# A change to a kernel

A Trainium2 kernel in raw Bass. Each change is traced through the code before it is run; then its result is given, and at the end why.

## The inputs

From the reference program:

~~~python
kernel_name = 'mk_seq_postln_d4_jaxref_r8_fc1d3a'
~~~

The reference program's inputs, by name, type and shape:

~~~text
L0_attn_x: float32 [4, 512, 128]
L0_attn_w_qkv: float32 [128, 384]
L0_attn_ln_w: float32 [128]
L0_attn_w_proj: float32 [128, 128]
L0_ffn_router_weight: float32 [16, 128]
L0_ffn_e_bias: float32 [16]
L0_ffn_gate_w: float32 [16, 64, 128]
L0_ffn_up_w: float32 [16, 64, 128]
L0_ffn_down_w: float32 [16, 128, 64]
L0_ffn_sh_gate_w: float32 [128, 128]
L0_ffn_sh_up_w: float32 [128, 128]
L0_ffn_sh_down_w: float32 [128, 128]
L1_attn_Wq: float32 [24, 128]
L1_attn_Wk: float32 [24, 128]
L1_attn_Wv: float32 [128, 128]
L1_attn_Wo: float32 [128, 128]
L1_attn_scale: float32 []
L1_ffn_w_g: float32 [128, 8]
L1_ffn_c_fc: float32 [8, 128, 512]
L1_ffn_c_proj: float32 [8, 512, 128]
L2_attn_w_aq: float32 [128, 8, 128]
L2_attn_w_ak: float32 [128, 8, 128]
L2_attn_w_av: float32 [128, 8, 128]
L2_attn_w_ao: float32 [8, 128, 128]
L2_ffn_positions: int32 [128]
L2_ffn_theta: float32 [32]
L2_ffn_gamma1: float32 [128]
L2_ffn_gamma2: float32 [128]
L2_ffn_q_w: float32 [128, 1024]
L2_ffn_q_b: float32 [1024]
L2_ffn_k_w: float32 [128, 1024]
L2_ffn_k_b: float32 [1024]
L2_ffn_v_w: float32 [128, 1024]
L2_ffn_v_b: float32 [1024]
L2_ffn_o_w: float32 [1024, 128]
L2_ffn_o_b: float32 [128]
L2_ffn_router_w: float32 [128, 31]
L2_ffn_router_b: float32 [31]
L2_ffn_sh_w1: float32 [128, 128]
L2_ffn_sh_b1: float32 [128]
L2_ffn_sh_w2: float32 [128, 128]
L2_ffn_sh_b2: float32 [128]
L2_ffn_re_w1: float32 [31, 128, 128]
L2_ffn_re_b1: float32 [31, 128]
L2_ffn_re_w2: float32 [31, 128, 128]
L2_ffn_re_b2: float32 [31, 128]
L3_attn_W_in: float32 [512, 128]
L3_attn_conv_w: float32 [256, 1, 4]
L3_attn_conv_b: float32 [256]
L3_attn_W_gates: float32 [512, 256]
L3_attn_b_gates: float32 [512]
L3_attn_forget_base: float32 [256]
L3_attn_W_out: float32 [128, 256]
L3_attn_gamma1: float32 [128]
L3_attn_gamma2: float32 [128]
L3_attn_W_grow: float32 [512, 128]
L3_attn_W_shrink: float32 [128, 256]
L3_ffn_task_ids: int32 [4]
L3_ffn_gw1: float32 [128, 256]
L3_ffn_gb1: float32 [256]
L3_ffn_gw2: float32 [256, 8]
L3_ffn_gb2: float32 [8]
L3_ffn_We1: float32 [8, 128, 256]
L3_ffn_be1: float32 [8, 256]
L3_ffn_We2: float32 [8, 256, 128]
L3_ffn_be2: float32 [8, 128]
L3_ffn_Ws1: float32 [128, 256]
L3_ffn_bs1: float32 [256]
L3_ffn_Ws2: float32 [256, 128]
L3_ffn_bs2: float32 [128]
~~~

## The kernel

This version passes the check below. Parts that the changes do not touch are left out, as marked.

~~~python
from contextlib import ExitStack
import numpy as np
import concourse.bass as bass
from concourse import mybir
F32 = mybir.dt.float32
BF16 = mybir.dt.bfloat16
U32 = mybir.dt.uint32
F32R = mybir.dt.float32r
ACT = mybir.ActivationFunctionType
ALU = mybir.AluOpType
AX = mybir.AxisListType
P = 128
B = 4
T = 512
N = B * T
NT = N // P
QT = T // P
NEG = -1.0e30
EXPERTS = 8
CAPACITY = int(2 * 1.25 * N / EXPERTS)
# ... lines 21 to 23 left out
def cols(c, n=T):
    return bass.ds(c * n, n)
class Stage:
    def __init__(self, core, name):
        self.core, self.nc, self.name = core, core.nc, name
# ... lines 29 to 36 left out
    def sb(self, name, shape, dtype=F32):
        return self.ctx.enter_context(self.nc.sbuf_tensor(f"{self.name}_{name}", shape, dtype))
    def sem(self, name):
        self.sems.append(self.nc.alloc_semaphore(f"{self.name}_{name}"))
        return self.sems[-1]
class Steps:
    def __init__(self, engine, sem, base=0):
        self.engine, self.sem, self.base, self.n = engine, sem, base, 0
# ... lines 45 to 49 left out
    def sync(self, sp):
        pass
    def tensor_early(self, pe):
        pass
    def tensor(self, pe, out_ready):
        pass
    def scalar(self, act):
        pass
    def vector(self, dve, b):
        pass
class Core:
    def __init__(self, nc, ctx, dram):
        self.nc, self.dram = nc, dram
        self.spent = []
        def sb(name, shape, dtype=F32):
            return ctx.enter_context(nc.sbuf_tensor(name, shape, dtype))
        self.x = sb("x_fm", [P, N])
        self.sum = sb("sum_fm", [P, N])
        self.psum = ctx.enter_context(nc.psum_tensor("psum", [P, 8, T], F32))
        self.ident = sb("ident", [P, P])
# ... lines 70 to 74 left out
        self.maskb = sb("maskb", [P, P], BF16)
# ... lines 76 to 79 left out
    core.spent = []
def keep_busy(core, pe, bank, n):
    for _ in range(n):
        core.nc.tensor.matmul(core.psum[:, bank, 0:T // 2], core.mean_w[:], core.rope_tables[:, 0, 0:T // 2], start=True, stop=True)
# ... lines 84 to 90 left out
    tables, scale = core.rope_tables, 64 ** -0.5
# ... lines 92 to 98 left out
        ident_loaded, angles_loaded, consts_loaded, tiles_ready, reduced, sin_ready, dve_step = (st.sem(n) for n in (
            "ident_loaded", "angles_loaded", "consts_loaded", "tiles_ready", "reduced", "sin_ready", "dve_step"))
# ... lines 101 to 118 left out
            def _(pe):
                pe.wait_ge(ident_loaded, 16)
                for b in range(B):
                    pe.wait_ge(x_loaded[b], 16)
                    for q in range(QT):
                        last = nc.tensor.transpose(core.psum[:, b, q * P:(q + 1) * P], xt[:, b * QT + q, :], core.ident[:])
                    last.then_inc(tiles_ready, 1)
            @block.scalar
            def _(act):
                for b in range(B):
                    act.wait_ge(tiles_ready, b + 1)
                    nc.scalar.activation(core.x[:, cols(b)], core.psum[:, b, :], ACT.Copy)
                act.wait_ge(reduced, 1)
                nc.scalar.activation(sin, ang[:], ACT.Sin).then_inc(sin_ready, 1)
                nc.scalar.activation(sin_h[:], ang[:], ACT.Sin, scale=0.5).then_inc(sin_ready, 1)
# ... lines 134 to 155 left out
        self.core, self.nc, self.src, self.dst, self.center, self.eps_col, self.gamma, self.src_ready = core, core.nc, src, dst, center, eps_col, gamma, src_ready
# ... lines 157 to 162 left out
    def wait(self, engine, b):
        engine.wait_ge(self.out_ready, b + 1)
# ... lines 165 to 177 left out
        to = self.sq[:, b % 2, :]
# ... lines 179 to 201 left out
    def __init__(self, core, first, second=None, ahead=None):
        self.core, self.first, self.second, self.ahead = core, first, second, ahead or Ahead()
        self.last = second or first
        self.wait = self.last.wait
    def sync(self, sp):
        self.ahead.sync(sp)
    def gpsimd(self, pool):
        if self.second is not None:
            for b in range(B):
                self.second.square(pool, self.core.nc.gpsimd, b)
# ... lines 212 to 259 left out
        head = Head(core, Norm(core, st, name, src, dst, center=True, eps_col=0), ahead=ahead)
        with core.nc.Block() as block:
            @block.sync
            def _(sp):
                head.sync(sp)
            @block.tensor
            def _(pe):
                head.tensor(pe)
            @block.scalar
            def _(act):
                head.scalar(act)
            @block.vector
            def _(dve):
                head.vector(dve)
class StoreFront(Ahead):
    def __init__(self, core, st):
        self.core = core
# ... lines 277 to 280 left out
        nc, core = self.core.nc, self.core
# ... lines 282 to 291 left out
    def vector(self, dve, b):
        if b >= 1:
            self.copy(dve, b - 1)
        if b == B - 1:
            self.copy(dve, b)
    def sync(self, sp):
        for b in range(B):
            sp.wait_ge(self.tiles_out, b + 1)
            sp.dma_start(self.out[:, b * QT:(b + 1) * QT, :], self.xt[:, b * QT:(b + 1) * QT, :]).then_inc(self.stored, 16)
        sp.wait_ge(self.stored, 16 * B)
# ... lines 302 to 312 left out
    def sync(self, sp):
        sp.dma_start(self.wqkv[:], self.dram["l0_wqkv"]).then_inc(self.loaded, 16)
        sp.dma_start(self.wmask[:], self.dram["c_wmask"]).then_inc(self.loaded, 16)
        sp.dma_start(self.vecs[:, 0:1], self.dram["l0_lnw"]).then_inc(self.loaded, 16)
        sp.dma_start(self.vecs[:, 1:5], self.dram["c_headmask"]).then_inc(self.loaded, 16)
        sp.dma_start(self.wproj[:], self.dram["l0_wproj"]).then_inc(self.loaded, 16)
def window_attention(core):
    nc, dram = core.nc, core.dram
    G, HG, W = 4, 4, 4
    L = 32
# ... lines 323 to 337 left out
        p_t = st.sb("p_t", [P, G, QT * HG * L])
# ... lines 339 to 499 left out
                def transpose(c, g):
                    dve.wait_ge(p_ready, G * c + g + 1)
                    nc.vector.transpose(p_t[:, g, :], p_sb[:, g, :]).then_inc(pt_ready, 1)
# ... lines 503 to 539 left out
SENT = -3.0e38
HIT = 3.0e38
PLACES = 4
# ... lines 543 to 546 left out
        self.core, self.x, self.resid = core, x, resid
        self.act_func, self.n_slots, self.ring, self.tiles, self.glu = act_func, n_slots, ring, tiles, glu
# ... lines 549 to 556 left out
        self.w_hi, self.w_lo = (st.sb(f"w_{n}", [P, ring, w_cols], F32R) for n in ("hi", "lo"))
        self.x_hi, self.x_lo = (st.sb(f"x_{n}", [P, N], F32R) for n in ("hi", "lo"))
        self.acc = [core.psum[:, 4 + b, :] for b in range(B)]
        self.w_loaded = [st.sem(f"w{r}_loaded") for r in range(ring)]
        self.x_rounded, self.w_rounded, self.w_split = (st.sem(n) for n in ("x_rounded", "w_rounded", "w_split"))
# ... lines 562 to 571 left out
    def round_x(self, act, head):
        for b in range(B):
            head.wait(act, b)
            self.core.nc.scalar.activation(self.x_hi[:, cols(b)], self.x[:, cols(b)], ACT.Copy).then_inc(self.x_rounded, 1)
# ... lines 576 to 587 left out
    up, tiles, ring, glu, n_slots = ex.up, ex.tiles, ex.ring, ex.glu, ex.n_slots
# ... lines 589 to 597 left out
        hi, lo = (st.sb(n, [P, PLACES, T], F32R) for n in ("hi", "lo"))
# ... lines 599 to 727 left out
                    return {} if ex.b1 is None else {"bias": ex.b1[:, s * tiles + t:s * tiles + t + 1]}
# ... lines 729 to 807 left out
        self.core, self.ex, self.x, self.n_experts = core, ex, x, n_experts
        self.KT = 2 if hid_dram is not None else 1
        self.rw = st.sb("rw", [P, self.KT, n_experts])
        self.bias = st.sb("bias", [P, n_experts])
# ... lines 812 to 825 left out
    def sync(self, sp):
        for to, of in self.loads:
            sp.dma_start(to, of).then_inc(self.loaded, 16)
        for s in range(self.ex.ring):
            self.ex.load_weights(sp, s)
    def tensor(self, pe, out_ready):
        if self.hw is None:
            pe.wait_ge(self.loaded, 16 * len(self.loads))
            for b in range(B):
                pe.wait_ge(out_ready, b + 1)
                for t in range(b * QT, (b + 1) * QT):
                    last = self.core.nc.tensor.matmul(self.logits[:, t, :], self.x[:, t * P:(t + 1) * P], self.rw[:, 0, :], start=True, stop=True)
            last.then_inc(self.logits_ready, 1)
# ... lines 839 to 841 left out
    rw, bias, logits, loaded, logits_ready, loads = front.rw, front.bias, front.logits, front.loaded, front.logits_ready, front.loads
# ... lines 843 to 845 left out
        scores = st.sb("scores", [P, NT, E])
# ... lines 847 to 849 left out
        mask = st.sb("mask", [P, NT, E])
# ... lines 851 to 870 left out
            def _(sp):
                head.sync(sp)
            @block.gpsimd
            def _(pool):
                for s in range(ex.ring):
                    ex.split_weights(pool, s)
                ex.split_x(pool)
# ... lines 878 to 1032 left out
    return Norm(core, st, name, core.sum, core.x, center=True, eps_col=0, **places)
# ... lines 1034 to 1039 left out
        front = RouterFront(core, st, ex, x=core.x, w_dram=d["l0_router"], n_experts=16, bias_dram=d["l0_ebias"], table=([P, 2, 16], d["c_tri"]))
        head = Head(core, layer_norm(core, st, "n0a"), ahead=front)
# ... lines 1042 to 1045 left out
        self.core = core
# ... lines 1047 to 1051 left out
        self.w1_hi, self.w1_lo = (st.sb(f"w1_{n}", [P, EXPERTS, T], F32R) for n in ("hi", "lo"))
# ... lines 1053 to 1060 left out
        for to, name in ((self.rw, "l1_router"), (self.counts, "c_counts"), (self.slot_base, "c_slotbase"), (self.home, "c_home")):
# ... lines 1062 to 1072 left out
    def tensor(self, pe, out_ready):
        pe.wait_ge(self.consts_loaded, 4 * 16)
        for b in range(B):
            pe.wait_ge(out_ready, b + 1)
            for t in range(b * QT, (b + 1) * QT):
                last = self.core.nc.tensor.matmul(self.logits[:, t, :], self.core.x[:, t * P:(t + 1) * P], self.rw[:], start=True, stop=True)
        last.then_inc(self.logits_ready, 1)
def capacity_router(core, front, head, rows, slots, chosen):
    nc = core.nc
    E = EXPERTS
# ... lines 1083 to 1094 left out
            def _(sp):
                head.sync(sp)
            @block.gpsimd
            def _(pool):
                pool.wait_ge(front.consts_loaded, 4 * 16)
                nc.gpsimd.tensor_copy(rows[:, :, :, P:P + 1].bitcast(U32), front.home[:].unsqueeze(3))
                for b in range(B):
                    pool.wait_ge(first_rows, b + 1)
                    tiles = slice(b * QT, (b + 1) * QT)
                    nc.gpsimd.tensor_copy(rows[:, tiles, 1, 0:P], rows[:, tiles, 0, 0:P])
# ... lines 1105 to 1167 left out
def capacity_experts(core, front, rows, slots, chosen, w1_hi, w1_lo):
    nc, dram = core.nc, core.dram
    E = EXPERTS
    J = CAPACITY // P
    HALF = 3
# ... lines 1173 to 1178 left out
        x_hi, x_lo = (st.sb(f"x_{n}", [P, 2, CAPACITY], F32R) for n in ("hi", "lo"))
# ... lines 1180 to 1183 left out
        (sent_first, sent, turned, x_rounded, x_split, hid_psum, hid_ready, out_psum, out_ready, returned, joined) = (st.sem(n) for n in (
            "sent_first", "sent", "turned", "x_rounded", "x_split", "hid_psum", "hid_ready", "out_psum", "out_ready", "returned", "joined"))
        (all_rounded, all_split, shares_ready, weight_ready, weight_psum, weight_copied, all_hid_psum, all_hid_ready, all_out_psum, weighed, added) = (
            st.sem(n) for n in ("all_rounded", "all_split", "shares_ready", "weight_ready", "weight_psum", "weight_copied", "all_hid_psum",
                                "all_hid_ready", "all_out_psum", "weighed", "added"))
# ... lines 1189 to 1324 left out
                def round_x(i):
                    for c in range(2):
                        act.wait_ge(turned, 2 * i + c + 1)
                        nc.scalar.activation(x_hi[:, i % 2, bass.ds(firsts[c], widths[c])], x_bank[c], ACT.Copy).then_inc(x_rounded, 1)
# ... lines 1329 to 1420 left out
        front = RouterFront(core, st, ex, x=core.x, w_dram=d["l3_router"], n_experts=8, bias_dram=d["l3_rbias"], hid_dram=d["l3_gw1"],
                            hid_bias_dram=d["l3_gb1"], more_loads=[(b1[:], d["l3_b1"]), (b2[:], d["l3_b2"])])
        head = Head(core, layer_norm(core, st, "n3a"), ahead=front)
        router(core, "r3", "softmax_top", front, head, top=2, gates_t=gt, ex=ex)
        experts(core, "e3", ex)
def rope_attention(core, name, front, head, *, x, heads):
    nc = core.nc
    G = 8
    NU = B * G
    RING = 5
    AHEAD = 2
    biased = front.v_bias is not None
    w, w_loaded, tables, tables_loaded, v_bias, o_bias = front.w, front.w_loaded, front.tables, front.tables_loaded, front.v_bias, front.o_bias
    merged = heads == 1
    dv = P // heads
    half = dv // 2
    halves = [(lo, lo + half if lo // half % 2 == 0 else lo - half) for lo in range(0, P, half)]
    order = (3, 0, 2, 1)
    per_unit = QT * heads
    n_items = NU * per_unit
    steps = NU * QT
    qk_cols = P + 1 if biased else P
    v_at, o_at = 2 * qk_cols, 2 * qk_cols + P
    copy_on_dve = [(j % 2 == 0 if heads == 2 else order[j % QT] in (3, 0)) for j in range(n_items)]
# ... lines 1445 to 1448 left out
    with Stage(core, name) as st:
        raw, swapped, rot = (st.sb(n, [P, 2, T]) for n in ("raw", "swapped", "rot"))
        qs, ks = (st.sb(n, [P, 3, T]) for n in "qk")
        vs = st.sb("v", [P, 4, QT, P])
        wvo = st.sb("wvo", [P, G, P]) if merged else None
        w_hi, w_lo = (st.sb(f"w_{n}", [P, G, 2, P], F32R) for n in ("hi", "lo"))
        x_hi, x_lo = (st.sb(f"x_{n}", [P, N], F32R) for n in ("hi", "lo"))
        w_rounded, w_split, x_rounded, x_split = (st.sem(n) for n in ("w_rounded", "w_split", "x_rounded", "x_split"))
        mask = st.sb("mask", [P, T])
        probs = st.sb("probs", [P, 4, T])
        p_t = st.sb("p_t", [P, 2, heads, QT, T])
        nmax = st.sb("nmax", [P, 8])
        rsum, rinv = (st.sb(n, [P, 2, QT, heads]) for n in ("rsum", "rinv"))
        rinv_wide, r_sb = (st.sb(n, [P, T]) for n in ("rinv_wide", "r_sb"))
        y = st.sb("y", [P, 2, T])
        swap_loaded = [st.sem(f"{n}_swapped") for n in "qk"]
        raw_ready = [st.sem(f"{n}_raw_ready") for n in "qk"]
        cos_ready = [st.sem(f"{n}_cos_ready") for n in "qk"]
# ... lines 1467 to 1471 left out
        mask_zeroed, mask_set = st.sem("mask_zeroed"), st.sem("mask_set")
        ring = [core.psum[:, k, :] for k in range(RING)]
        misc = [core.psum[:, RING + k, :] for k in range(2)]
# ... lines 1475 to 1477 left out
        with nc.Block() as block:
# ... lines 1479 to 1518 left out
            def _(pe):
                def project_q(V):
# ... lines 1521 to 1534 left out
                def project_k(V):
# ... lines 1536 to 1550 left out
                def prepare():
# ... lines 1552 to 1562 left out
                def scores(K):
# ... lines 1564 to 1575 left out
                def transpose(K, h):
                    j, q = K * heads + h, order[K % QT]
                    pe.wait_ge(probs_ready, j + 1)
                    for k in range(q + 1):
                        last = nc.tensor.transpose(ring[j % RING][:, k * P:(k + 1) * P], probs[:, j % 4, k * P:(k + 1) * P], core.ident[:])
                    last.then_inc(pt_psum, 1)
                def values(U, key_tiles):
# ... lines 1583 to 1617 left out
                def between(U, slot):
# ... lines 1619 to 1662 left out
            def _(act):
                def unrotated(V, j):
# ... lines 1665 to 1669 left out
                    at = (j + 1) * qk_cols - 1
                    bias = {"bias": w[:, g, at:at + 1]} if biased else {}
                    nc.scalar.activation(raw[:, j, :], misc[j], ACT.Identity, **bias).then_inc(raw_ready[j], 1)
                def exponential(K):
# ... lines 1674 to 1676 left out
                    for j, h in step_items(K):
# ... lines 1678 to 1680 left out
                        nc.scalar.activation(probs[:, j % 4, 0:(q + 1) * P], ring[j % RING][:, 0:(q + 1) * P], ACT.Exp, scale=-1.0,
                                             bias=nmax[:, j % 8:j % 8 + 1], accum_out=rsum[:, U % 2, q, h:h + 1]).then_inc(probs_ready, 1)
                def copy_t(K):
# ... lines 1684 to 1696 left out
                def round_w(g):
                    act.wait_ge(w_loaded[g], 16)
                    pair = w[:, g, 0:2 * qk_cols].rearrange("p (j n) -> p j n", j=2)[:, :, 0:P]
                    nc.scalar.activation(w_hi[:, g, :, :], pair, ACT.Copy).then_inc(w_rounded, 1)
                def round_x(b):
                    head.wait(act, b)
                    nc.scalar.activation(x_hi[:, cols(b)], x[:, cols(b)], ACT.Copy).then_inc(x_rounded, 1)
# ... lines 1704 to 1711 left out
                for K in range(steps):
# ... lines 1713 to 1721 left out
                    if n == 1 and 1 <= U < B:
                        round_x(U)
                    if n == 2 and U >= 1:
                        copy_sums(U - 1)
                copy_sums(NU - 1)
            @block.vector
            def _(dve):
                def cosine(V, j):
                    dve.wait_ge(raw_ready[j], V + 1)
                    if V >= 1:
                        dve.wait_ge(qk_ready, 2 * V - 1 + j)
                    nc.vector.tensor_tensor(rot[:, j, :], raw[:, j, :], tables[:, 2 * j, :], ALU.mult).then_inc(cos_ready[j], 1)
                def copy_v(V):
                    g = V % G
                    dve.wait_ge(v_psum, V + 1)
                    if V >= 4:
                        dve.wait_ge(values_done, heads * (V - 3))
                    bias = v_bias[:, g * P:(g + 1) * P].unsqueeze(1).to_broadcast([P, QT, P])
                    nc.vector.tensor_tensor(vs[:, V % 4, :, :], misc[0].rearrange("p (t d) -> p t d", d=P), bias, ALU.add).then_inc(v_ready, 1)
                def prepare():
                    for k, to in enumerate([vs[:, b, :, :].rearrange("p t d -> p (t d)") for b in range(B)]
                                           + [wvo[:, 4 * k:4 * k + 4, :].rearrange("p g d -> p (g d)") for k in range(2)]):
                        dve.wait_ge(prep_psum, k + 1)
                        nc.vector.tensor_copy(to, (ring + [acc])[k]).then_inc(prep_done, 1)
                def maximum(K, which=slice(None)):
                    q = order[K % QT]
                    for j, h in step_items(K)[which]:
                        dve.wait_ge(s_ready, j + 1)
                        if j >= 8:
                            dve.wait_ge(probs_ready, j - 7)
                        s = ring[j % RING][:, 0:(q + 1) * P]
                        nc.vector.tensor_tensor_reduce(s, s, mask[:, (QT - 1 - q) * P:], scale=-1.0, scalar=-SENT, op0=ALU.add, op1=ALU.min,
                                                       accum_out=nmax[:, j % 8:j % 8 + 1]).then_inc(max_ready, 1)
                def copy_t(K):
                    U, q = K // QT, order[K % QT]
                    for j, h in step_items(K):
                        if copy_on_dve[j]:
                            dve.wait_ge(pt_psum, j + 1)
                            if U >= 2:
                                dve.wait_ge(values_done, heads * (U - 1))
                            nc.vector.tensor_copy(p_t[:, U % 2, h, 0:q + 1, q * P:(q + 1) * P],
                                                  ring[j % RING][:, 0:(q + 1) * P].rearrange("p (k n) -> p k n", n=P)).then_inc(copied_dve, 1)
                def inverse_sums(U):
                    dve.wait_ge(probs_ready, per_unit * (U + 1))
                    if U >= 2:
                        dve.wait_ge(wide_ready, U - 1)
                    nc.vector.reciprocal(rinv[:, U % 2, :, :], rsum[:, U % 2, :, :]).then_inc(rinv_ready, 1)
                def normalise(U):
                    dve.wait_ge(values_done, heads * (U + 1))
                    dve.wait_ge(r_copied, U + 1)
                    if U >= 2:
                        dve.wait_ge(out_done, U - 1)
                    nc.vector.tensor_tensor(y[:, U % 2, :], misc[1], r_sb[:], ALU.mult).then_inc(y_ready, 1)
                def add_out(b):
                    dve.wait_ge(out_done, (b + 1) * G)
                    if biased:
                        nc.vector.scalar_tensor_tensor(core.sum[:, cols(b)], acc, o_bias[:], x[:, cols(b)], ALU.add, ALU.add).then_inc(sum_done, 1)
                    else:
                        nc.vector.tensor_tensor(core.sum[:, cols(b)], acc, x[:, cols(b)], ALU.add).then_inc(sum_done, 1)
                def low_w(g):
                    dve.wait_ge(w_rounded, g + 1)
                    pair = w[:, g, 0:2 * qk_cols].rearrange("p (j n) -> p j n", j=2)[:, :, 0:P]
                    nc.vector.tensor_tensor(w_lo[:, g, :, :], pair, w_hi[:, g, :, :].bitcast(F32), ALU.subtract).then_inc(w_split, 1)
                def low_x(b):
                    dve.wait_ge(x_rounded, b + 1)
                    nc.vector.tensor_tensor(x_lo[:, cols(b)], x[:, cols(b)], x_hi[:, cols(b)].bitcast(F32), ALU.subtract).then_inc(x_split, 1)
                nc.vector.memset(mask[:], 0.0).then_inc(mask_zeroed, 1)
                dve.wait_ge(mask_zeroed, 1)
                nc.vector.tensor_copy(mask[:, T - P:T], core.maskb[:]).then_inc(mask_set, 1)
                head.vector(dve)
                dve.wait_ge(mask_set, 1)
                low_x(0)
                for g in range(AHEAD + 1):
                    low_w(g)
                dve.wait_ge(tables_loaded, 32 if biased else 16)
                for V in range(AHEAD):
                    cosine(V, 0)
                    if merged:
                        cosine(V, 1)
                    else:
                        copy_v(V)
                if merged:
                    prepare()
                maximum(0)
                for K in range(steps):
                    U, n = K // QT, K % QT
                    if K + 1 == steps:
                        copy_t(K)
                    elif heads == 2 and n == QT - 1:
                        maximum(K + 1, slice(0, 1))
                        copy_t(K)
                        maximum(K + 1, slice(1, 2))
                    else:
                        maximum(K + 1)
                        copy_t(K)
                    if n == 0 and U >= 1:
                        inverse_sums(U - 1)
                    if n == 0 and U >= 2 and (U - 1) % G == 0:
                        add_out((U - 1) // G - 1)
                    if n == 1 and U + AHEAD < NU:
                        cosine(U + AHEAD, 0)
                        if merged:
                            cosine(U + AHEAD, 1)
                        else:
                            copy_v(U + AHEAD)
                    if n == 1 and U + AHEAD + 1 < G:
                        low_w(U + AHEAD + 1)
                    if n == 1 and 1 <= U < B:
                        low_x(U)
                    if n == 2 and U >= 1:
                        normalise(U - 1)
# ... lines 1833 to 1838 stand in the diff
        self.w_dram, self.table_dram, self.v_bias_dram, self.o_bias_dram = w_dram, table_dram, v_bias_dram, o_bias_dram
        qk_cols = P + 1 if biased else P
        self.w = st.sb(f"{name}_w", [P, self.G, 2 * qk_cols + 2 * P])
        self.tables = tables if tables is not None else st.sb(f"{name}_tables", [P, 4, T])
        self.v_bias = st.sb(f"{name}_v_bias", [P, self.G * P]) if biased else None
        self.o_bias = st.sb(f"{name}_o_bias", [P, 1]) if biased else None
        self.w_loaded = [st.sem(f"{name}_w{g}_loaded") for g in range(self.G)]
        self.tables_loaded = st.sem(f"{name}_tables_loaded")
    def sync(self, sp):
        sp.dma_start(self.w[:, 0, :], self.w_dram[0]).then_inc(self.w_loaded[0], 16)
        if self.table_dram is not None:
            sp.dma_start(self.tables[:], self.table_dram).then_inc(self.tables_loaded, 16)
        if self.v_bias is not None:
            sp.dma_start(self.v_bias[:], self.v_bias_dram.partition_broadcast(P)).then_inc(self.tables_loaded, 16)
            sp.dma_start(self.o_bias[:], self.o_bias_dram).then_inc(self.tables_loaded, 16)
        for g in range(1, self.G):
            sp.dma_start(self.w[:, g, :], self.w_dram[g]).then_inc(self.w_loaded[g], 16)
def attn2(core):
# ... lines 1857 to 1863 stand in the diff
        high = st.sb("high", [P, 4, T], BF16)
        rest = st.sb("rest", [P, 4, T])
        middle = st.sb("middle", [P, 4, T], BF16)
        (proj_ready, high_ready, rest_ready, middle_ready, parts_dve, parts_pool, v_psum, v_zero, v_ones) = (
            st.sem(n) for n in ("proj_ready", "high_ready", "rest_ready", "middle_ready", "parts_dve", "parts_pool", "v_psum", "v_zero", "v_ones"))
        items = [(b, kind, g) for b in range(B) for kind in range(2) for g in range(2)]
        ps = [core.psum[:, k, :] for k in range(4)]
        def wait_parts(engine, n):
            engine.wait_ge((parts_dve, parts_pool)[n % 2], n // 2 + 1)
        with nc.Block() as block:
            @block.sync
            def _(sp):
                head.sync(sp)
            @block.tensor
            def _(pe):
                head.tensor(pe)
                pe.wait_ge(scores_loaded, 2 * 16)
                pe.wait_ge(head.ahead.scaled, 1)
                for n, (b, kind, g) in enumerate(items):
                    if kind == 0 and g == 0:
                        head.wait(pe, b)
                    if n in (2, 3):
                        pe.wait_ge(head.first.ln_ready, n + 1)
                    if n >= 4:
                        pe.wait_ge(rest_ready, n - 3)
                    nc.tensor.matmul(ps[n % 4], w_wide[:, kind, g, :], core.x[:, cols(b)], start=True, stop=True).then_inc(proj_ready, 1)
                    if kind == 1 and g == 1:
                        for t in range(QT):
                            at = b * T + t * P
                            last = nc.tensor.matmul(core.psum[:, 4 + b, t * P:(t + 1) * P], core.x[:, at:at + P], wv[:], start=True, stop=True)
                        last.then_inc(v_psum, 1)
                pe.wait_ge(rest_ready, len(items) - 3)
                keep_busy(core, pe, 0, 9)
            @block.scalar
            def _(act):
                def high_of(n):
                    kind = items[n][1]
                    act.wait_ge(proj_ready, n + 1)
                    if n >= 4:
                        act.wait_ge(rest_ready, n - 3)
                    bias = {"bias": part_cols[:, 4:5]} if kind == 1 else {}
                    nc.scalar.activation(high[:, n % 4, :], ps[n % 4], ACT.Identity, **bias).then_inc(high_ready, 1)
                def middle_of(n):
# ... lines 1907 to 1910 left out
                    nc.scalar.activation(middle[:, n % 4, :], rest[:, n % 4, :], ACT.Identity,
                                         scale=part_cols[:, 2 * kind + 1:2 * kind + 2]).then_inc(middle_ready, 1)
# ... lines 1913 to 1920 left out
            def _(pool):
                nc.gpsimd.memset(v_aug[:], 0.0).then_inc(v_zero, 1)
                for n in range(1, len(items), 2):
                    b, kind, g = items[n]
                    pool.wait_ge(middle_ready, n + 1)
                    to = (q_parts, k_parts)[kind][:, g, cols(b)]
                    nc.gpsimd.tensor_tensor(to, middle[:, n % 4, :], rest[:, n % 4, :], ALU.add).then_inc(parts_pool, 1)
            @block.vector
            def _(dve):
# ... lines 1930 to 1939 left out
                for n, (b, kind, g) in enumerate(items):
# ... lines 1941 to 1953 left out
def direction_attention(core, q_parts, k_parts, v_aug, w_out, sum_spread, out_loaded, following):
    nc = core.nc
    H = 4
# ... lines 1957 to 1960 left out
    with Stage(core, "a1") as st:
        mask_wide = st.sb("mask_wide", [P, QT, P], BF16)
        tops = st.sb("tops", [P, 2, H, QT, 4])
        nmax = st.sb("nmax", [P, QT, H])
# ... lines 1965 to 1972 left out
        (zeroed, mask_ready, tops_set, first_ready, top_ready, nparts_ready, rows_ready, q_ready, s_ready, probs_ready, values_done, y_ready,
# ... lines 1974 to 1991 left out
        with nc.Block() as block:
# ... lines 1993 to 2017 left out
            def _(pe):
# ... lines 2019 to 2063 left out
                def values(s):
# ... lines 2065 to 2200 left out
        self.core = core
# ... lines 2202 to 2208 left out
        self.scale = st.sb("scale", [P, 1])
# ... lines 2210 to 2222 left out
        core = self.core
# ... lines 2224 to 2227 left out
        core, nc = self.core, self.core.nc
# ... lines 2229 to 2240 left out
        front = DirectionFront(core, st)
# ... lines 2242 to 2262 left out
        front = RouterFront(core, st, ex, x=an, w_dram=d["l2_router"], n_experts=31, bias_dram=d["l2_rbias"],
                            more_loads=[(b1[:], d["l2_b1"]), (b2[:], d["l2_b2"])])
# ... lines 2265 to 2267 left out
class HawkFront(Ahead):
    def __init__(self, core, st):
        d = core.dram
        C, K = 2, 4
# ... lines 2272 to 2275 left out
        self.cols = st.sb("cols", [P, 8])
# ... lines 2277 to 2282 left out
    def sync(self, sp):
        for to, of in self.loads:
            sp.dma_start(to[:], of).then_inc(self.loaded, 16)
# ... lines 2286 to 2289 left out
        front = HawkFront(core, st)
# ... lines 2291 to 2293 left out
def recurrence(core, front, head, xn, x2):
    nc = core.nc
    K = 4
    C = 2
    with Stage(core, "rc") as st:
# ... lines 2299 to 2311 left out
        both = st.sb("both", [P, B, T])
        z_ready, m_gate_ready, prod_ready, m_out_ready, both_ready, sum_done = (st.sem(n) for n in (
# ... lines 2314 to 2320 left out
            def _(sp):
                head.sync(sp)
# ... lines 2323 to 2557 left out
        core = Core(nc, ctx, dram)
# ... lines 2559 to 2628 left out
        for at in range(32 * h, 32 * h + 24, 4):
# ... lines 2630 to 2681 left out
~~~

## The check

Each version is built for the chip and then run in the instruction-level simulator with its race detector on. The run must end, and the outputs must be finite and agree with the reference within bounds. A version can fail by a data race, a semaphore race, a deadlock, NaN or inf, wrong values, a read of memory that it has not written, or a refusal by the build. The simulator fills memory that was never written with NaN and refuses most reads of bytes that still belong to an earlier tile.

## Change 1, to the kernel above

~~~diff
--- before.py
+++ after.py
@@ -1833,6 +1833,384 @@
                 inverse_sums(NU - 1)
                 normalise(NU - 1)
                 add_out(B - 1)
+def token_attention(core, name, front, head, *, x):
+    nc = core.nc
+    G = 8
+    NU = B * G
+    RING = 5
+    AHEAD = 3
+    w, w_loaded, tables, tables_loaded = front.w, front.w_loaded, front.tables, front.tables_loaded
+    half = P // 2
+    halves = [(0, half), (half, 0)]
+    order = (3, 0, 2, 1)
+    steps = NU * QT
+    v_at, o_at = 2 * P, 3 * P
+    blocks = 2 * NT
+    copy_on_dve = (3, 0)
+    def copies(K, on_dve):
+        return sum((order[k % QT] in copy_on_dve) == on_dve for k in range(K + 1))
+    def block_of(U):
+        return U + QT - 1
+    def blocks_before(U):
+        b, g = U // G, U % G
+        return 8 * b + (4 if g < 4 else 8)
+    with Stage(core, name) as st:
+        raw, swapped, rot = (st.sb(n, [P, 2, T]) for n in ("raw", "swapped", "rot"))
+        qs, ks = (st.sb(n, [P, 3, T]) for n in "qk")
+        total = st.sb("total", [P, B, QT, P])
+        xw = st.sb("xw", [P, QT, G, P])
+        wvo_hi, wvo_lo = (st.sb(f"wvo_{n}", [P, G, P], F32R) for n in ("hi", "lo"))
+        w_hi, w_lo = (st.sb(f"w_{n}", [P, G, 2, P], F32R) for n in ("hi", "lo"))
+        x_hi, x_lo = (st.sb(f"x_{n}", [P, N], F32R) for n in ("hi", "lo"))
+        mask = st.sb("mask", [P, T])
+        probs = st.sb("probs", [P, 4, T])
+        p_t = st.sb("p_t", [P, 2, QT, T])
+        nmax = st.sb("nmax", [P, 8])
+        rsum, rinv = (st.sb(n, [P, 2, QT]) for n in ("rsum", "rinv"))
+        y = st.sb("y", [P, 2, QT, P])
+        swap_loaded = [st.sem(f"{n}_swapped") for n in "qk"]
+        raw_ready = [st.sem(f"{n}_raw_ready") for n in "qk"]
+        cos_ready = [st.sem(f"{n}_cos_ready") for n in "qk"]
+        (w_rounded, w_split, x_rounded, x_split, wvo_rounded, wvo_split, mask_zeroed, mask_set, proj_ready, prep_psum, sin_ready, qk_ready,
+         s_ready, max_ready, probs_ready, pt_psum, copied_dve, copied_act, rinv_ready, xw_psum, xw_ready, values_done, y_ready, added,
+         turned, sum_done) = (st.sem(n) for n in (
+             "w_rounded", "w_split", "x_rounded", "x_split", "wvo_rounded", "wvo_split", "mask_zeroed", "mask_set", "proj_ready", "prep_psum",
+             "sin_ready", "qk_ready", "s_ready", "max_ready", "probs_ready", "pt_psum", "copied_dve", "copied_act", "rinv_ready",
+             "xw_psum", "xw_ready", "values_done", "y_ready", "added", "turned", "sum_done"))
+        total_set = [st.sem(f"{n}_total_set") for n in ("even", "odd")]
+        ring = [core.psum[:, k, :] for k in range(RING)]
+        misc = [core.psum[:, RING + k, :] for k in range(2)]
+        val = core.psum[:, 7, :]
+        with nc.Block() as block:
+            @block.sync
+            def _(sp):
+                head.sync(sp)
+                for V in range(NU):
+                    for j in range(2):
+                        sp.wait_ge(raw_ready[j], V + 1)
+                        if V >= 1:
+                            sp.wait_ge(qk_ready, 2 * V - 1 + j)
+                        for lo, hi in halves:
+                            sp.dma_start(swapped[hi:hi + half, j, :], raw[lo:lo + half, j, :]).then_inc(swap_loaded[j], 16)
+            @block.gpsimd
+            def _(pool):
+                def rotate(V):
+                    for j, to in enumerate((qs, ks)):
+                        pool.wait_ge(swap_loaded[j], (V + 1) * 32)
+                        nc.gpsimd.tensor_tensor(swapped[:, j, :], swapped[:, j, :], tables[:, 2 * j + 1, :], ALU.mult).then_inc(sin_ready, 1)
+                        pool.wait_ge(sin_ready, 2 * V + j + 1)
+                        pool.wait_ge(cos_ready[j], V + 1)
+                        if V >= 3:
+                            pool.wait_ge(s_ready, QT * (V - 2))
+                        nc.gpsimd.tensor_tensor(to[:, V % 3, :], rot[:, j, :], swapped[:, j, :], ALU.add).then_inc(qk_ready, 1)
+                def accumulate(U):
+                    b = U // G
+                    pool.wait_ge(y_ready, U + 1)
+                    if U % G == 0:
+                        pool.wait_ge(total_set[b % 2], b // 2 + 1)
+                    else:
+                        pool.wait_ge(added, U)
+                    nc.gpsimd.tensor_tensor(total[:, b, :, :], total[:, b, :, :], y[:, U % 2, :, :], ALU.add).then_inc(added, 1)
+                head.gpsimd(pool)
+                pool.wait_ge(tables_loaded, 16)
+                for V in range(NU):
+                    rotate(V)
+                    if V >= AHEAD:
+                        accumulate(V - AHEAD)
+                for U in range(NU - AHEAD, NU):
+                    accumulate(U)
+            @block.tensor
+            def _(pe):
+                def project_q(V):
+                    b, g = V // G, V % G
+                    if V < G:
+                        pe.wait_ge(w_split, g + 1)
+                    if g == 0:
+                        pe.wait_ge(x_split, b + 1)
+                    if V > AHEAD:
+                        pe.wait_ge(xw_ready, min(V + 1, blocks))
+                    elif V == AHEAD:
+                        pe.wait_ge(xw_ready, QT)
+                    if V >= 1:
+                        pe.wait_ge(raw_ready[0], V)
+                    nc.tensor.matmul(misc[0], w_hi[:, g, 0, :], x_hi[:, cols(b)], start=True, stop=False)
+                    nc.tensor.matmul(misc[0], w_lo[:, g, 0, :], x_hi[:, cols(b)], start=False, stop=False)
+                    nc.tensor.matmul(misc[0], w_hi[:, g, 0, :], x_lo[:, cols(b)], start=False, stop=True).then_inc(proj_ready, 1)
+                def project_k(V):
+                    b, g = V // G, V % G
+                    if V >= 1:
+                        pe.wait_ge(raw_ready[1], V)
+                    if V - AHEAD > G:
+                        pe.wait_ge(sum_done, (V - AHEAD - 1) // G)
+                    nc.tensor.matmul(misc[1], w_hi[:, g, 1, :], x_hi[:, cols(b)], start=True, stop=False)
+                    nc.tensor.matmul(misc[1], w_lo[:, g, 1, :], x_hi[:, cols(b)], start=False, stop=False)
+                    nc.tensor.matmul(misc[1], w_hi[:, g, 1, :], x_lo[:, cols(b)], start=False, stop=True).then_inc(proj_ready, 1)
+                def prepare():
+                    head.wait(pe, B - 1)
+                    for k, bank in enumerate((ring[4], val)):
+                        for g in range(4 * k, 4 * k + 4):
+                            if g >= 1:
+                                pe.wait_ge(w_loaded[g], 16)
+                            last = nc.tensor.matmul(bank[:, g % 4 * P:(g % 4 + 1) * P], w[:, g, v_at:v_at + P], w[:, g, o_at:o_at + P], start=True, stop=True)
+                        last.then_inc(prep_psum, 1)
+                    for b in range(B):
+                        for t in range(QT):
+                            last = nc.tensor.transpose(ring[b][:, t * P:(t + 1) * P], x[:, b * T + t * P:b * T + (t + 1) * P], core.ident[:])
+                        last.then_inc(prep_psum, 1)
+                def block_bank(m):
+                    return val if m in (0, 2) else misc[0]
+                def head_block(m):
+                    b, h, t = m // 8, m % 8 // 4, m % 4
+                    to, at = block_bank(m), slice(b * T + t * P, b * T + (t + 1) * P)
+                    if m == 0:
+                        pe.wait_ge(wvo_split, 2)
+                    elif m < QT:
+                        pe.wait_ge(xw_ready, m - 1)
+                    if to is not val:
+                        pe.wait_ge(raw_ready[0], max(m, AHEAD))
+                    nc.tensor.matmul(to, x_hi[:, at], wvo_hi[:, 4 * h:4 * h + 4, :].rearrange("p g d -> p (g d)"), start=True, stop=False)
+                    nc.tensor.matmul(to, x_hi[:, at], wvo_lo[:, 4 * h:4 * h + 4, :].rearrange("p g d -> p (g d)"), start=False, stop=False)
+                    nc.tensor.matmul(to, x_lo[:, at], wvo_hi[:, 4 * h:4 * h + 4, :].rearrange("p g d -> p (g d)"), start=False, stop=True).then_inc(xw_psum, 1)
+                def scores(K):
+                    U, q = K // QT, order[K % QT]
+                    if K % QT == 0:
+                        pe.wait_ge(qk_ready, 2 * U + 2)
+                    if K >= RING:
+                        on_dve = order[(K - RING) % QT] in copy_on_dve
+                        pe.wait_ge(copied_dve if on_dve else copied_act, copies(K - RING, on_dve))
+                    elif K < B:
+                        pe.wait_ge(total_set[K % 2], K // 2 + 1)
+                    else:
+                        pe.wait_ge(wvo_split, 1)
+                    nc.tensor.matmul(ring[K % RING][:, 0:(q + 1) * P], qs[:, U % 3, q * P:(q + 1) * P], ks[:, U % 3, 0:(q + 1) * P],
+                                     start=True, stop=True).then_inc(s_ready, 1)
+                def transpose(K):
+                    q = order[K % QT]
+                    pe.wait_ge(probs_ready, K + 1)
+                    for k in range(q + 1):
+                        last = nc.tensor.transpose(ring[K % RING][:, k * P:(k + 1) * P], probs[:, K % 4, k * P:(k + 1) * P], core.ident[:])
+                    last.then_inc(pt_psum, 1)
+                def values(U, queries):
+                    g = U % G
+                    if queries[0] == QT - 1:
+                        pe.wait_ge(xw_ready, blocks_before(U))
+                        if U >= 1:
+                            pe.wait_ge(y_ready, U)
+                        pe.wait_ge(copied_dve, 2 * (U + 1))
+                        pe.wait_ge(copied_act, 2 * (U + 1))
+                    for q in queries:
+                        for k in range(q + 1):
+                            last = nc.tensor.matmul(val[:, q * P:(q + 1) * P], p_t[:, U % 2, k, q * P:(q + 1) * P], xw[:, k, g, :],
+                                                    start=k == 0, stop=k == q)
+                    if queries[-1] == 0:
+                        last.then_inc(values_done, 1)
+                def turn_back(b):
+                    pe.wait_ge(added, G * (b + 1))
+                    if b + 1 < B:
+                        pe.wait_ge(raw_ready[1], G * (b + 1) + 1 + AHEAD)
+                    for t in range(QT):
+                        last = nc.tensor.transpose(misc[1][:, t * P:(t + 1) * P], total[:, b, t, :], core.ident[:])
+                    last.then_inc(turned, 1)
+                def between(U, n):
+                    V = U + AHEAD
+                    if n == 0 and U == 0:
+                        head_block(0)
+                    if n == 1:
+                        if U == 0:
+                            head_block(1)
+                            head_block(2)
+                        elif block_of(U) < blocks:
+                            head_block(block_of(U))
+                        if U >= 1:
+                            values(U - 1, (3,))
+                    if n == 2:
+                        if U == 0:
+                            head_block(3)
+                        else:
+                            values(U - 1, (2, 1, 0))
+                        if U > 1 and U % G == 1:
+                            turn_back(U // G - 1)
+                    if n == 3 and V < NU:
+                        project_q(V)
+                        project_k(V)
+                head.tensor(pe)
+                keep_busy(core, pe, 6, 5)
+                for V in range(AHEAD - 1):
+                    project_q(V)
+                    project_k(V)
+                prepare()
+                pe.wait_ge(raw_ready[1], AHEAD - 1)
+                keep_busy(core, pe, 6, 6)
+                project_q(AHEAD - 1)
+                project_k(AHEAD - 1)
+                scores(0)
+                for K in range(steps):
+                    U, n = K // QT, K % QT
+                    if K + 1 < steps:
+                        scores(K + 1)
+                    transpose(K)
+                    between(U, n)
+                for n in range(QT - 1):
+                    between(NU, n)
+                keep_busy(core, pe, 0, 8)
+                turn_back(B - 1)
+                keep_busy(core, pe, 0, 3)
+            @block.scalar
+            def _(act):
+                def unrotated(V, j):
+                    act.wait_ge(proj_ready, 2 * V + j + 1)
+                    if V >= 1:
+                        act.wait_ge(swap_loaded[j], V * 32)
+                        act.wait_ge(cos_ready[j], V)
+                    nc.scalar.activation(raw[:, j, :], misc[j], ACT.Identity).then_inc(raw_ready[j], 1)
+                def exponential(K):
+                    U, q = K // QT, order[K % QT]
+                    if K % QT == 0 and U >= 2:
+                        act.wait_ge(rinv_ready, U - 1)
+                    act.wait_ge(max_ready, K + 1)
+                    if K >= 4:
+                        act.wait_ge(pt_psum, K - 3)
+                    nc.scalar.activation(probs[:, K % 4, 0:(q + 1) * P], ring[K % RING][:, 0:(q + 1) * P], ACT.Exp, scale=-1.0,
+                                         bias=nmax[:, K % 8:K % 8 + 1], accum_out=rsum[:, U % 2, q:q + 1]).then_inc(probs_ready, 1)
+                def copy_t(K):
+                    U, q = K // QT, order[K % QT]
+                    if q not in copy_on_dve:
+                        act.wait_ge(pt_psum, K + 1)
+                        if U >= 2:
+                            act.wait_ge(values_done, U - 1)
+                        nc.scalar.activation(p_t[:, U % 2, 0:q + 1, q * P:(q + 1) * P],
+                                             ring[K % RING][:, 0:(q + 1) * P].rearrange("p (k n) -> p k n", n=P), ACT.Copy).then_inc(copied_act, 1)
+                def copy_block(m):
+                    b, h, t = m // 8, m % 8 // 4, m % 4
+                    act.wait_ge(xw_psum, m + 1)
+                    if b >= 1:
+                        act.wait_ge(values_done, 8 * (b - 1) + 4 * (h + 1))
+                    bank = val if m in (0, 2) else misc[0]
+                    nc.scalar.activation(xw[:, t, 4 * h:4 * h + 4, :].rearrange("p g d -> p (g d)"), bank, ACT.Copy).then_inc(xw_ready, 1)
+                def round_w(g):
+                    act.wait_ge(w_loaded[g], 16)
+                    pair = w[:, g, 0:2 * P].rearrange("p (j n) -> p j n", j=2)
+                    nc.scalar.activation(w_hi[:, g, :, :], pair, ACT.Copy).then_inc(w_rounded, 1)
+                def round_x(b):
+                    head.wait(act, b)
+                    nc.scalar.activation(x_hi[:, cols(b)], x[:, cols(b)], ACT.Copy).then_inc(x_rounded, 1)
+                head.scalar(act)
+                round_x(0)
+                for g in range(AHEAD):
+                    round_w(g)
+                for V in range(AHEAD - 1):
+                    unrotated(V, 0)
+                    unrotated(V, 1)
+                for k, bank in enumerate((ring[4], val)):
+                    act.wait_ge(prep_psum, k + 1)
+                    nc.scalar.activation(wvo_hi[:, 4 * k:4 * k + 4, :].rearrange("p g d -> p (g d)"), bank, ACT.Copy).then_inc(wvo_rounded, 1)
+                for b in range(1, B, 2):
+                    act.wait_ge(prep_psum, 2 + b + 1)
+                    nc.scalar.activation(total[:, b, :, :].rearrange("p t d -> p (t d)"), ring[b], ACT.Copy).then_inc(total_set[1], 1)
+                exponential(0)
+                for K in range(steps):
+                    U, n = K // QT, K % QT
+                    if K + 1 < steps:
+                        exponential(K + 1)
+                    copy_t(K)
+                    if n == 0 and U + AHEAD - 1 < NU:
+                        unrotated(U + AHEAD - 1, 0)
+                        unrotated(U + AHEAD - 1, 1)
+                    if U == 0 and n < 3:
+                        for m in ((0,), (1, 2), (3,))[n]:
+                            copy_block(m)
+                    if n == 1 and U + AHEAD < G:
+                        round_w(U + AHEAD)
+                    if n == 1 and 1 <= U < B:
+                        round_x(U)
+                    if n == 2 and U >= 1 and block_of(U) < blocks:
+                        copy_block(block_of(U))
+            @block.vector
+            def _(dve):
+                def cosine(V, j):
+                    dve.wait_ge(raw_ready[j], V + 1)
+                    if V >= 1:
+                        dve.wait_ge(qk_ready, 2 * V - 1 + j)
+                    nc.vector.tensor_tensor(rot[:, j, :], raw[:, j, :], tables[:, 2 * j, :], ALU.mult).then_inc(cos_ready[j], 1)
+                def maximum(K):
+                    q = order[K % QT]
+                    dve.wait_ge(s_ready, K + 1)
+                    if K >= 8:
+                        dve.wait_ge(probs_ready, K - 7)
+                    s = ring[K % RING][:, 0:(q + 1) * P]
+                    nc.vector.tensor_tensor_reduce(s, s, mask[:, (QT - 1 - q) * P:], scale=-1.0, scalar=-SENT, op0=ALU.add, op1=ALU.min,
+                                                   accum_out=nmax[:, K % 8:K % 8 + 1]).then_inc(max_ready, 1)
+                def copy_t(K):
+                    U, q = K // QT, order[K % QT]
+                    if q in copy_on_dve:
+                        dve.wait_ge(pt_psum, K + 1)
+                        if U >= 2:
+                            dve.wait_ge(values_done, U - 1)
+                        nc.vector.tensor_copy(p_t[:, U % 2, 0:q + 1, q * P:(q + 1) * P],
+                                              ring[K % RING][:, 0:(q + 1) * P].rearrange("p (k n) -> p k n", n=P)).then_inc(copied_dve, 1)
+                def inverse_sums(U):
+                    dve.wait_ge(probs_ready, QT * (U + 1))
+                    if U >= 2:
+                        dve.wait_ge(y_ready, U - 1)
+                    nc.vector.reciprocal(rinv[:, U % 2, :], rsum[:, U % 2, :]).then_inc(rinv_ready, 1)
+                def normalise(U):
+                    dve.wait_ge(values_done, U + 1)
+                    dve.wait_ge(rinv_ready, U + 1)
+                    if U >= 2:
+                        dve.wait_ge(added, U - 1)
+                    nc.vector.tensor_tensor(y[:, U % 2, :, :], val.rearrange("p (t d) -> p t d", d=P),
+                                            rinv[:, U % 2, :].unsqueeze(2).to_broadcast([P, QT, P]), ALU.mult).then_inc(y_ready, 1)
+                def sum_out(b):
+                    dve.wait_ge(turned, b + 1)
+                    nc.vector.tensor_copy(core.sum[:, cols(b)], misc[1]).then_inc(sum_done, 1)
+                def low_w(g):
+                    dve.wait_ge(w_rounded, g + 1)
+                    pair = w[:, g, 0:2 * P].rearrange("p (j n) -> p j n", j=2)
+                    nc.vector.tensor_tensor(w_lo[:, g, :, :], pair, w_hi[:, g, :, :].bitcast(F32), ALU.subtract).then_inc(w_split, 1)
+                def low_x(b):
+                    dve.wait_ge(x_rounded, b + 1)
+                    nc.vector.tensor_tensor(x_lo[:, cols(b)], x[:, cols(b)], x_hi[:, cols(b)].bitcast(F32), ALU.subtract).then_inc(x_split, 1)
+                nc.vector.memset(mask[:], 0.0).then_inc(mask_zeroed, 1)
+                dve.wait_ge(mask_zeroed, 1)
+                nc.vector.tensor_copy(mask[:, T - P:T], core.maskb[:]).then_inc(mask_set, 1)
+                head.vector(dve)
+                dve.wait_ge(mask_set, 1)
+                low_x(0)
+                for g in range(AHEAD):
+                    low_w(g)
+                dve.wait_ge(tables_loaded, 16)
+                for V in range(AHEAD - 1):
+                    cosine(V, 0)
+                    cosine(V, 1)
+                for k, bank in enumerate((ring[4], val)):
+                    dve.wait_ge(wvo_rounded, k + 1)
+                    nc.vector.tensor_tensor(wvo_lo[:, 4 * k:4 * k + 4, :].rearrange("p g d -> p (g d)"), bank,
+                                            wvo_hi[:, 4 * k:4 * k + 4, :].rearrange("p g d -> p (g d)").bitcast(F32), ALU.subtract).then_inc(wvo_split, 1)
+                for b in range(0, B, 2):
+                    dve.wait_ge(prep_psum, 2 + b + 1)
+                    nc.vector.tensor_copy(total[:, b, :, :].rearrange("p t d -> p (t d)"), ring[b]).then_inc(total_set[0], 1)
+                maximum(0)
+                for K in range(steps):
+                    U, n = K // QT, K % QT
+                    if K + 1 < steps:
+                        maximum(K + 1)
+                    copy_t(K)
+                    if n == 0 and U >= 1:
+                        inverse_sums(U - 1)
+                    if n == 1 and U + AHEAD - 1 < NU:
+                        cosine(U + AHEAD - 1, 0)
+                        cosine(U + AHEAD - 1, 1)
+                    if n == 1 and U + AHEAD < G:
+                        low_w(U + AHEAD)
+                    if n == 1 and 1 <= U < B:
+                        low_x(U)
+                    if n == 2 and U >= 1:
+                        normalise(U - 1)
+                    if n == 3 and U > 1 and U % G == 1:
+                        sum_out(U // G - 1)
+                inverse_sums(NU - 1)
+                normalise(NU - 1)
+                sum_out(B - 1)
 class RopeFront(Ahead):
     def __init__(self, core, st, name, *, w_dram, biased, tables=None, table_dram=None, v_bias_dram=None, o_bias_dram=None):
         self.G = 8
@@ -1857,7 +2235,7 @@
     with Stage(core, "a2f") as st:
         front = RopeFront(core, st, "a2", w_dram=core.dram["l2_heads"], biased=False, table_dram=core.dram["c_rope2"])
         head = Head(core, layer_norm(core, st, "n1f", xc=(5, 3, 4, 7), var=(0, 1)), ahead=front)
-        rope_attention(core, "a2", front, head, x=core.x, heads=1)
+        token_attention(core, "a2", front, head, x=core.x)
 def direction_scores(core, head, w_wide, wv, part_cols, q_parts, k_parts, v_aug, scores_loaded):
     nc = core.nc
     with Stage(core, "a1p") as st:
~~~

### Trace

1. The diff, in order.
- The new `token_attention` stage allocates `total`, `xw`, `wvo_hi/lo`, `w_hi/lo`, `x_hi/lo`, `p_t`, `y`, `rsum` and `rinv`. Ring is banks 0-4, misc is 5 and 6, val is 7.
- SP performs the half swaps; Pool runs `rotate` and `accumulate` on `total`.
- PE adds `head_block`, token-major `values` and `turn_back`.
- ACT adds `copy_block`, the wvo rounding and the odd `total` copies.
- DVE adds `wvo_lo`, the even `total` copies, `normalise` with per-query `rinv`, and `sum_out`.
- `attn2` calls it instead of `rope_attention(heads=1)`.

2. Space, in KiB per partition. Old stage: raw/swapped/rot 12, q/k 12, vs 8, wvo 4, w 16, x 16, mask 2, probs 8, p_t 16, rinv_wide and r_sb 4, y 4: 102. New stage: 12, 12, total 8, xw 16, wvo pair 8, 16, 16, 2, 8, 16, y 4: 118. The front adds 16 for `w` and 8 for tables. Printed core `x` and `sum` are 16. That is 158, leaving about 50 of the 208 usable for the unseen core tables and norm buffers. The complete total cannot be formed, but nothing printed approaches the limit.

3. Algebra. Previously y was x-weighted and then multiplied by wvo as lhsT [din, dout]. Now `x_hi[:, at]` as lhsT against `wvo` gives [token, dout]. `values` uses lhsT `p_t` [key, query] and rhs `xw[:, k, g, :]` [key, dout], giving [query, dout]. `rsum[:, U % 2, q:q+1]` is also per query partition, so the `rinv` broadcast has the right axes. `total` starts as transposed x, which supplies the residual, and `turn_back` restores feature-major. The old `prepare` on PE is left out, so the storage of the v and o weights cannot be compared.

4. Preamble. PE `project_q(0)` waits `w_split` 1 and `x_split` 1. `project_q(1)` waits `raw_ready[0]` 1. ACT `unrotated(1)` needs `swap_loaded` 32 and `cos_ready` 1; DVE `cosine(0)` supplies the latter. `cosine(1,0)` needs `qk_ready` 1 from Pool `rotate(0)`. No item needs a later PE step. `prepare` then writes banks 4, 7 and 0-3 after `head.wait(pe, B - 1)`, so the norm banks (5,3,4,7) and (0,1) are finished.

5. Do the first scores overwrite prepared banks? `prep_psum` is 1, 2 for wvo and 3..6 for b = 0..3, matching `2 + b + 1`. Scores 0,1,2,3 wait `total_set[0]`>=1, `[1]`>=1, `[0]`>=2, `[1]`>=2; score 4 waits `wvo_split` 1. Head block 0 waits `wvo_split` 2 before overwriting val. Closed for all six banks.

6. Unit 0 head blocks. m=0 goes to val. m=1 goes to misc[0], with `raw_ready[0]`>=3 after projection 2. m=2 goes to val with `xw_ready`>=1. m=3 goes to misc[0] with `xw_ready`>=2. ACT at n=0 runs `unrotated(2)` and copies 0; n=1 copies 1 and 2; n=2 copies 3. PE `project_q(3)` at n=3 waits `xw_ready` 4. ACT's exponentials at K=1,2,3 use scores issued before each head block, so no cycle appears.

7. Later blocks. At U=1, m=4 waits raw 4, which ACT gives at U=1 n=0; copy 4 makes `xw_ready` 5; `project_q(4)` waits 5. At U=13, m=16 waits raw 16 and `project_q(16)` waits 17. The last, U=28, has m=31 and `project_q(31)` waits 32. `min(V + 1, blocks)` never exceeds 32.

8. Is `xw` overwritten early? m=8 at U=5 waits `values_done` 4, thus units 0-3, the readers of heads 0-3, are done. m=12 waits 8; m=28 waits 24. PE reaches those counts one unit earlier. Reads: `values(8)` waits 12 blocks, copied at U=8 n=2, and is issued at U=9. `values(0)` waits 4. Both directions close.

9. Does head block 8 read `x_hi/x_lo` of batch 1 before they exist? It runs at U=5 n=1, before `project_q(8)` waits `x_split` 2. Its `raw_ready[0]`>=8 comes from ACT `unrotated(7)` at U=5, after `round_x(1)` at U=1. For `x_lo`, DVE did `low_x(1)` at U=1 n=1. `scores(K+1)` has waited `copied_dve` counts from DVE copies of unit 4. The Trainium skill (TensorE page) calls ACT and DVE strict FIFO, so completion of those later instructions covers the earlier writes. For m=16 and 24 the distance is larger. The order is indirect but present.

10. Ring reuse. `scores(5)` waits copy of K=0: `copies(0, True)`=1. K=7 waits K=2 on ACT: 1. K=8 waits K=3 on ACT: 2. `probs` at K waits `pt_psum` K-3, `nmax` waits `probs_ready` K-7, and `rsum` waits `rinv_ready` U-1. These match 4, 8 and 2 slots. `p_t` waits `values_done` U-1 for two slots; `values(U)` waits 2(U+1) copies on each engine.

11. Val bank. `values(0)` waits `xw_ready` 4, after copy 2. `values(U)` waits `y_ready` U. Queries run 3,2,1,0, each group closed before the next begins. By the PSUM page, `first_mm` clears bits and not data, so finished slices remain. The DVE read waits `values_done`, issued on the final matmul.

12. Pool and y. After `rotate(V)`, `accumulate(V-3)` waits `y_ready` V-2, given in DVE unit V-2 at n=2. `rotate(V+1)` is wanted by PE only at the end of unit V, and `cosine(V+1)` occurs in DVE unit V-1. `normalise(U)` waits `added` U-1, matching two y slots. Each accumulate within a batch waits `added` U; first ones wait their `total_set`. The q/k ring waits `s_ready` 4(V-2), three slots. Closed.

13. Bank 6. `turn_back(0)` at U=9 n=2 waits `added` 8 and `raw_ready[1]` 12; projection 11 was consumed by ACT at U=9 n=0. `accumulate(7)` follows `rotate(10)`, fed by DVE unit 8. `project_k(12)` at U=9 n=3 waits `sum_done` 1. DVE reaches `sum_out(0)` at K=39 after `maximum(40)`, whose score PE issued just before, so no cycle. V=20 waits 2 and V=28 waits 3. For b=3, `scores(124)` required `qk_ready` 64, which covers ACT's read of projection 31; `sum_out(3)` follows `turned` 4.

14. Tail and fillers. `between(32, 1)` and `(32, 2)` finish unit 31; `keep_busy` on bank 0 comes after `copied_dve` 64, so K=125's copy is done. The second bank-6 filler waits `raw_ready[1]` 2. The first writes bank 6 with the norm's listed banks elsewhere; the norm's body is left out. Weights: three `low_w` initially, then g=3..7 at U=0..4 n=1, ahead of `project_q(U+3)` at n=3.

15. Legality. Pool touches only SBUF. `wvo_lo` and `normalise` each have one PSUM input. PSUM outputs are fp32 and at most 512 columns. F32R operands are paired with F32R.

16. No fault survives. The riskiest new access is head block 8's `x_lo` read, closed through `copied_dve` after `low_x(1)` on the FIFO DVE. The forecast is a pass, with residual doubt on unseen norm lines and unseen space.

Verdict before the run: it passes the check (chance of passing: 84 in 100).

### Result

The version passed the check. It also gave the right result on a Trainium2 chip.

## Why change 1 passed

A near version failed with a data race:

~~~text
PsumBankConflict: PSUM bank conflict (core 0): DVE READ(psum) and the earlier PE WRITE(psum) both use PSUM bank 6, partitions 0-31, and nothing orders them: the earlier instruction is PE instruction #2764 and engine DVE is only synchronized with PE instructions through #2757.
Prior Instruction I-7401 :  PE Matmult out=[dt.float32@psum_set+3072:[[4096, 128], [1, 512]]] in=[dt.float32r@a2_x_hi_set+512:[[2048, 128], [1, 512]], dt.float32r@a2_w_lo_set+1152:[[2048, 128], [1, 128]]] start_tensor_calc=False stop_tensor_calc=False tile_size=(128, 128) tile_position=(0, 0) 
[cut]
~~~

From that version to this one:

~~~diff
--- before.py
+++ after.py
@@ -1941,6 +1941,6 @@
                     if V >= 1:
                         pe.wait_ge(raw_ready[1], V)
-                    if V > G + AHEAD:
-                        pe.wait_ge(sum_done, (V - AHEAD - 2) // G)
+                    if V - AHEAD > G:
+                        pe.wait_ge(sum_done, (V - AHEAD - 1) // G)
                     nc.tensor.matmul(misc[1], w_hi[:, g, 1, :], x_hi[:, cols(b)], start=True, stop=False)
                     nc.tensor.matmul(misc[1], w_lo[:, g, 1, :], x_hi[:, cols(b)], start=False, stop=False)
~~~

The easiest place to break is bank 6, `misc[1]`, which `turn_back`, `sum_out` and `project_k` share. At U=9 n=2 the PE writes batch 0's transposes there and raises `turned`. At n=3 of the same unit it issues `project_k(12)` into the same bank. The DVE copies the bank out in `sum_out(0)` and raises `sum_done`. Now `if V - AHEAD > G` with `(V - AHEAD - 1) // G` gives a wait of 1 at V=12, 2 at V=20 and 3 at V=28, each one the copy of the batch just turned back.

The near version computed `(V - AHEAD - 2) // G`: 7 // 8 = 0 at V=12, 1 at V=20 and 2 at V=28, always one copy short. Its message fits: the PE write is at `psum_set+3072`, which is bank 6, with `x_hi` at 512 (b=1) and `w_lo` at 1152 = 4*256 + 128 (g=4, k half), so V=12. The part of the message shown does not print the DVE instruction, but `sum_out` is the stage's only DVE read of `misc[1]`. The last PE instruction that DVE is synchronized with, #2757, is seven before #2764. That is `scores(40)`, which `maximum(40)` waits for just before `sum_out(0)`: two transposes, three matmuls of `project_q(12)` and two of `project_k(12)` follow it.

The deciding rule comes from the message: two engines used one bank with nothing ordering them. The Trainium skill's PSUM page says the same, and that a collision on the chip is an error with wrong data. The near version on a chip: not run.

In the other direction, `raw_ready[1]` >= 12 keeps `turn_back(0)` behind ACT's read of projection 11.

The trace in hindsight. The forecast was right. Step 13 decided it: it names `sum_done` 1, 2 and 3 at V=12, 20 and 28, and also checks `raw_ready[1]` 12 and that `maximum(40)` causes no cycle. 

Step 16 ranks head block 8's `x_lo` read as riskiest; the near run shows bank 6 as the place that actually broke, and step 13 had closed it. Step 3's account of the former `values`, step 4's claim that the norm banks are finished, and the first filler in step 14 rest partly on left-out lines. The result settles that space sufficed, that the unseen norm lines raise no fault in the simulator, and that the values are right, in the simulator and on a chip.

To carry over. When a software-pipelined stage lends one PSUM bank to another producer, evaluate the guard's count at the first writer after each loan (here V=12, 20, 28): a floor division shifted by one waits for the previous copy, or for none.
